# A change to a kernel

A Trainium2 kernel in raw Bass. Each change is traced through the code before it is run; then its result is given, and at the end why.

## The inputs

From the reference program:

~~~python
kernel_name = 'mk_xattn_ffn_d1_seqx_r4_c2f571'
~~~

The reference program's inputs, by name, type and shape:

~~~text
x: float32 [8, 512, 512]
ctx_2048: float32 [8, 64, 512]
itok_Sx4_0_63: int32 [512, 4]
L0_xattn_desc_router: float32 [64, 512]
L0_xattn_W_q: float32 [512, 512]
L0_xattn_b_q: float32 [512]
L0_ffn_Wg: float32 [8, 512]
L0_ffn_W1: float32 [1792, 512]
L0_ffn_W2: float32 [512, 1792]
L0_ffn_W3: float32 [1792, 512]
L0_ffn_A1: float32 [8, 32, 512]
L0_ffn_B1: float32 [8, 1792, 32]
L0_ffn_A2: float32 [8, 32, 1792]
L0_ffn_B2: float32 [8, 512, 32]
L0_ffn_A3: float32 [8, 32, 512]
L0_ffn_B3: float32 [8, 1792, 32]
~~~

## The kernel

This version passes the check below. Parts that the changes do not touch are left out, as marked.

~~~python
import concourse.bass as bass
from concourse import mybir
from contextlib import ExitStack
P = 128
B, S, H, F = 8, 512, 512, 1792
N, TOK = 64, 4
E, R = 8, 32
ER = E * R
KC = H // P
TT = S // P
FC = F // P
PAIRS = FC // 2
# ... lines 13 to 18 left out
PURE = 2 * (FIRST_FINE - MIXED)
FINE = 2 * (B - FIRST_FINE)
HALF = E // 2
# ... lines 22 to 25 left out
SLOT_WIN = ((0, 1, 0, 0, 2, 2, 10, 11), (2, 3, 10, 12, 10, 12, 12, 13))
# ... lines 27 to 31 left out
C_HOT, C_PAIR = 0, 2 * E
C_RW, C_RS, C_NB, C_ID = 2 * E + 4, 2 * E + 6, 2 * E + 7, 2 * E + 8
TABLE = 32
UPB, DNB, LORA = 2 * KC * P, H, 2 * 2 * P
RING = 5
# ... lines 37 to 122 left out
EX = E + 1
WS = N + EX
GROUPS = ((0, 4), (4, 6), (6, 7), (7, 8))
POOLED = 2
GROUP_IN = {hi: g for g, (lo, hi) in enumerate(GROUPS[:-1])}
PAD = 8
def group_of(g):
    lo, hi = GROUPS[g]
# ... lines 131 to 133 left out
def squares_b_at(b):
    return 2 * TT * (b + 2) - 2 if b < B - 2 else TT * (B + b + 1)
# ... lines 136 to 152 left out
def build(nc, io, out):
    def dram(name, shape, dt=f32):
        return nc.dram_tensor(name, shape, dt, kind="Internal").ap()
# ... lines 156 to 160 left out
    hot_scr, rw_scr = dram("hot_scr", (B, C_RW, S), bf16), dram("rw_scr", (B, 2, S))
    with ExitStack() as ctx:
# ... lines 163 to 166 left out
        def sem(name):
            return ctx.enter_context(nc.semaphore(name))
        def bank(name):
            return ctx.enter_context(nc.psum_tensor(name, [P, 512], f32))
        ident = sb("ident", [P, P])
        A_sel = sb("A_sel", [P, 2, 2, KC, 2, P], f32r)
        B2_sel = sb("B2_sel", [P, 2, 2, H], f32r)
        upb, upl = [sb("upb0", [P, 2, 2, H], f32r)], [sb("upl0", [P, 2, 2, 2, P], f32r)]
        acc, tab = [sb("acc0", [P, TT, H])], pair("tab", [P, TT, TABLE])
        xn, xs = pair("xn", [P, H]), sb("xs", [P, KC, S])
        sel_t, hot_t = sb("sel_t", [TABLE, S]), sb("hot_t", [TABLE, S], bf16)
        spread = sb("spread", [2 * E, 4, P], bf16)
# ... lines 179 to 185 left out
        with ExitStack() as early:
            def fr(name, shape, dt=f32):
                return sb(name, shape, dt, early)
            desc_nat, wg_nat, bq_nat = fr("desc_nat", [N, H]), fr("wg_nat", [E, H]), fr("bq_nat", [KC, P])
            wq_nat, bq_col, bq_wide = fr("wq_nat", [P, KC, H]), fr("bq_col", [P, KC]), fr("bq_wide", [P, KC, P])
            desc_t = fr("desc_t", [P, KC, N])
            ctx_t = fr("ctx_t", [P, KC, B * N])
            w_score, cw = fr("w_score", [P, KC, P]), fr("cw", [N, B * EX])
            ctx_in = fr("ctx_in", [N, B, H])
            tok_i, tok_f = fr("tok_i", [P, TT, TOK], i32), fr("tok_f", [P, TT, TOK])
            member, hit = fr("member", [P, TT, N]), fr("hit", [P, TT, N])
            penalty = fr("penalty", [P, TT, N])
            row = [fr(f"row{r}", [P, TT, H]) for r in range(RING)]
# ... lines 199 to 205 stand in the diff
            v_a, ln_a, nt_a = fr("v_a", [P, B, TT]), fr("ln_a", [P, B, TT]), fr("nt_a", [P, B, TT])
            v_b, ln_b, nt_b = fr("v_b", [P, B, TT]), fr("ln_b", [P, B, TT]), fr("nt_b", [P, B, TT])
            rs_a = fr("rs_a", [P, B, TT])
# ... lines 209 to 211 left out
            gp_b, eg_b = fr("gp_b", [P, B, TT]), fr("eg_b", [P, B, TT])
            den, w_two = fr("den", [P, TT, 1]), fr("w_two", [P, TT, 2])
            xg, lg = fr("xg", [P, B, TT, EX]), fr("lg", [P, TT, EX])
# ... lines 215 to 239 left out
            iota_set, iota_exp, iota_cls = fr("iota_set", [P, N]), fr("iota_exp", [P, E]), fr("iota_cls", [P, NCLASS])
# ... lines 241 to 263 left out
        xt_hi, xt_lo = sb("xt_hi", [P, KC, S], f32r), sb("xt_lo", [P, KC, S], f32r)
        am_hi, am_lo = sb("am_hi", [P, 2, 2, 2, S], f32r), sb("am_lo", [P, 2, 2, 2, S], f32r)
        mask = pair("mask", [P, 2, 2, S], bf16)
        rw = sb("rw", [P, 2, S])
        gate0, gate1 = pair("gate0_", [P, S]), pair("gate1_", [P, S])
        p_hi, p_lo = pair("p_hi", [P, S], f32r), pair("p_lo", [P, S], f32r)
        q_hi, q_lo = pair("q_hi", [P, S], f32r), pair("q_lo", [P, S], f32r)
        s_hi, s_lo = pair("s_hi", [P, S], f32r), pair("s_lo", [P, S], f32r)
        s_raw = sb("s_raw", [P, S])
        acc.append(sb("acc1", [P, TT, H]))
        g_acc = sb("g_acc", [P, 2, 2, S])
        def a_nat(m, a):
            return row[3][:, m * 2 + a, :]
        def up_from(c):
            return row[0][:, :, :].rearrange("p i c -> p (i c)")[:, 0:UPB + LORA] if c == 1 else up_nat
        def dn_from(c):
            return row[1][:, :, :].rearrange("p i c -> p (i c)")[:, 0:DNB + ER] if c == 1 else dn_nat
        def b2_nat(k):
            return row[4][:, :, :].rearrange("p i c -> p (i c)")[:, k * ER:(k + 1) * ER]
        xA, xA2, xB, xB2 = bank("xA"), bank("xA2"), bank("xB"), bank("xB2")
# ... lines 284 to 290 stand in the diff
        turn_bank = (dp[0], dp[1], dp[2], dp[0])
        consts, desc_in, wq_in, tok_in = sem("consts"), sem("desc_in"), sem("wq_in"), sem("tok_in")
        a_in, b2_in, wg_in, ctx_in_s = sem("a_in"), sem("b2_in"), sem("wg_in"), sem("ctx_loaded")
        x_in = [sem(f"x_in{r}") for r in range(RING)]
        desc_ready, desc_done = sem("desc_ready"), sem("desc_done")
        sw_ready, sw_done, sum_ready, sum_done = sem("sw_ready"), sem("sw_done"), sem("sum_ready"), sem("sum_done")
        ctx_ready, ctx_done, cw_ready, cw_done = sem("ctx_ready"), sem("ctx_done"), sem("cw_ready"), sem("cw_done")
        order, order_z = sem("order"), sem("order_z")
        sq, ln_done = sem("sq"), sem("ln_done")
# ... lines 300 to 306 stand in the diff
        m2_done, rank_ready, pos_done, scat = sem("m2_done"), sem("rank_ready"), sem("pos_done"), sem("scat")
        cnt_ready, idx_done = sem("cnt_ready"), sem("idx_done")
        small_t, small_hi, small_lo = sem("small_t"), sem("small_hi"), sem("small_lo")
# ... lines 310 to 323 left out
        x1_out, cls_zero = sem("x1_out"), sem("cls_zero")
# ... lines 325 to 339 left out
        xr = io["x"].rearrange("b (i p) h -> b p i h", p=P)
        out_rows = out.rearrange("b s h -> (b s) h")
        @block.sync
        def _(sp):
            def load_x(b):
                r = b % RING
                if b >= RING:
                    sp.wait_ge(x1_out, 16 * (b - RING + 1))
# ... lines 348 to 353 stand in the diff
                    sp.dma_start(up_nat[:, col:col + H], io[name][rows, :]).then_inc(up_one_in if c == 1 else up_nat_in, 16)
                for name, col in (("B1", 2 * H), ("B3", 2 * H + ER)):
                    sp.dma_start(up_nat[:, col:col + ER].rearrange("p (e r) -> p e r", e=E),
                                 io[name][:, rows, :].rearrange("e f r -> f e r")).then_inc(up_one_in if c == 1 else up_nat_in, 16)
            def load_dn_nat(c):
                rows, dn_nat = slice(c * P, (c + 1) * P), dn_from(c)
                sp.dma_start(dn_nat[:, 0:H].rearrange("p (k f) -> p k f", k=KC),
                             io["W2"][:, rows].rearrange("(k p) f -> p k f", p=P)).then_inc(dn_one_in if c == 1 else dn_nat_in, 16)
                sp.dma_start(dn_nat[:, H:H + ER].rearrange("p (a f) -> p a f", a=2),
                             io["A2"].rearrange("e r f -> (e r) f")[:, rows].rearrange("(a p) f -> p a f", p=P))\
# ... lines 364 to 366 left out
            def store_up(c):
# ... lines 368 to 372 left out
                for to, at in ((slice(0, P), slice(0, P)), (slice(P, WRAP), slice(0, WRAP - P))):
# ... lines 374 to 415 left out
            def load_up_lora(b, c):
                j = c % 2
                sp.wait_ge(x3b, b * FC + c - 1)
                for u, s in HALVES:
                    to = flat(up_tile(j, u, s)).rearrange("p s m f -> p (s m f)")
                    if fine(b):
                        src = up_windows[c, bass.ds(window_of(b, u, s), 2), :, :].rearrange("o r x -> (o r) x")
# ... lines 423 to 430 left out
            def load_dn(b, g):
                sp.wait_ge(dp_ready, dp_o(b, g - 1, 0 if ending(b, g) else TT) if g else DP_AT[b])
                for j in range(2):
# ... lines 434 to 436 left out
                    for u, s in HALVES:
                        to = flat(dn_tile(j, u, s)).rearrange("p s c -> p (s c)")
                        if fine(b):
                            src = dnw_scr[2 * g + j, window_of(b, u, s), :, :, :].rearrange("p s r -> p (s r)")
                            sp.dma_start(to[:, 0:P], src).then_inc(dn_in[j], 16)
                        else:
                            sp.dma_start(to, dnl_scr[2 * g + j, tile_of(b, u, s), :, :]).then_inc(dn_in[j], 16)
            def load_selected(b):
# ... lines 445 to 451 left out
                if fine(b):
                    sp.wait_ge(dp_ready, DP_AT[b])
                    for u, s in HALVES:
                        to = flat(B2_sel[:, u, :, :]).rearrange("p s c -> p (s c)")[s * P // 2:(s + 1) * P // 2, :]
                        src = b2_windows[bass.ds(window_of(b, u, s), 2), :, :].rearrange("o r x -> (o r) x")
                        sp.dma_start(to, src).then_inc(bs_in, 16)
            sp.dma_start(wq_nat[:, :, :], io["W_q"].rearrange("(k p) d -> p k d", p=P)).then_inc(wq_in, 16)
            for b in range(RING):
                load_x(b)
                if b == 0:
                    sp.dma_start(ctx_in[:, :, :], io["ctx"].rearrange("b n h -> n b h")).then_inc(ctx_in_s, 16)
# ... lines 463 to 468 left out
            for b in range(B):
                sp.wait_ge(x1_done, TT * (b + 1))
                sp.dma_start(x1_scr[b * S:(b + 1) * S, :].rearrange("(i p) h -> p i h", p=P), row[b % RING][:, :, :])\
# ... lines 472 to 485 stand in the diff
            sp.wait_ge(wt_ready, W_AT[0, 2] + 1)
            load_up_nat(2)
            sp.wait_ge(wt_ready, W_AT[0, 4] + 1)
            load_dn_nat(2)
            sp.wait_ge(small_lo, 6)
# ... lines 491 to 524 left out
        def _(pool):
# ... lines 526 to 535 left out
            def step(ins):
                steps[0] += 1
                ins.then_inc(class_step, 1)
# ... lines 539 to 609 left out
            def gather_rows(b):
                if b:
                    pool.wait_ge(ids_done, b + 1)
                else:
                    pool.wait_ge(x1_out, 16 * B)
# ... lines 615 to 627 left out
            def load_masks(b):
# ... lines 629 to 631 left out
                for s in range(2):
                    for x in range(2):
                        if fine(b):
                            src = hot_scr[b, C_PAIR + 2 * s:C_PAIR + 2 * s + 2, :]
                            pool.dma_start(mask[b % 2][x * P // 2:(x + 1) * P // 2, s, 0, :],
                                           src.unsqueeze(1).to_broadcast([2, R, S])).then_inc(mask_in, 16)
                        else:
                            src = hot_scr[b, s * E + x * HALF:s * E + (x + 1) * HALF, :]
                            pool.dma_start(mask[b % 2][:, s, x, :],
                                           src.unsqueeze(1).to_broadcast([HALF, R, S])).then_inc(mask_in, 16)
# ... lines 642 to 662 left out
            pool.memset(ident[:, :], 0.0).then_inc(consts, 1)
# ... lines 664 to 667 left out
            pool.memset(w_score[:, :, :], 0.0).then_inc(consts, 1)
            pool.memset(tri[:, :], 1.0).then_inc(consts, 1)
            pool.wait_ge(consts, 5)
            pool.memset(w_score[:, :, WS - 1:WS], 1.0 / H).then_inc(consts, 1)
# ... lines 672 to 734 left out
        def _(pe):
            def product(dst, operands, start):
# ... lines 737 to 743 left out
                for y, (lhs, rhs) in enumerate(passes):
                    mm = pe.matmul(dst, lhs, rhs, start=start and y == 0, stop=y == len(passes) - 1,
                                   skip_group_check=True)
                return mm
            def rows_front(b):
                pe.wait_ge(x_in[b % RING], 64 * (b // RING + 1))
                for i in range(TT):
                    if b == 1:
                        pe.wait_ge(ctx_done, i + 1)
                    elif b >= 2:
                        pe.wait_ge(x1_done, TT * (b - 2) + (i + 1))
                    for k in range(KC):
                        mm = pe.transpose(pt[i][:, k * P:(k + 1) * P], row[b % RING][:, i, k * P:(k + 1) * P],
# ... lines 757 to 776 stand in the diff
                if b:
                    pe.wait_ge(wdt_done, b)
                for i in range(TT):
                    mm = pe.transpose(p_wd[0:N, i * P:(i + 1) * P], wd[:, i, :], ident[:, :])
                mm.then_inc(wdt_ready, 1)
            def mixture(b):
                pe.wait_ge(wdt_done, b + 1)
                if b < B - 1:
                    pe.wait_ge(rows_done, TT * (b + 1) + TT)
# ... lines 786 to 788 left out
            def turn_context():
                pe.wait_ge(ctx_in_s, 16)
                pe.wait_ge(rows_done, TT)
                for k in range(KC):
                    for b in range(B):
                        mm = pe.transpose(pt[k][:, b * N:(b + 1) * N], ctx_in[:, b, k * P:(k + 1) * P],
                                          ident[0:N, 0:N])
                    mm.then_inc(ctx_ready, 1)
            def context_products():
                for b in range(B):
                    for k in range(KC):
                        mm = pe.matmul(p_misc[0:N, b * EX:(b + 1) * EX], ctx_t[:, k, b * N:(b + 1) * N],
                                       w_score[:, k, N:WS], start=(k == 0), stop=(k == KC - 1))
                mm.then_inc(cw_ready, 1)
            def mixture_logits(b):
# ... lines 804 to 806 left out
                groups = sum(1 for t in GROUP_IN if t < b)
                if groups:
                    pe.wait_ge(rank_read, groups)
# ... lines 810 to 813 left out
            def ranks(g):
                first, n = group_of(g)
                pe.wait_ge(m2_done, g + 1)
# ... lines 817 to 823 stand in the diff
                pe.matmul(dst, tri[:, :], c3[g][:, PAD:PAD + n, :], start=True, stop=False)
                pe.matmul(dst, ones[:, :], m2[:, first:first + n, :], start=False, stop=True).then_inc(rank_ready, 1)
            pe.wait_ge(consts, 3)
            pe.wait_ge(desc_in, 32)
            for k in range(KC):
                pe.transpose(p_misc[:, k * N:(k + 1) * N], desc_nat[:, k * P:(k + 1) * P], ident[0:N, 0:N])
            pe.transpose(p_misc[:, KC * N:KC * N + KC], bq_nat[:, :], ident[0:KC, 0:KC])
            pe.wait_ge(wg_in, 16)
            for k in range(KC):
                mm = pe.transpose(p_misc[:, 384 + k * E:384 + (k + 1) * E], wg_nat[:, k * P:(k + 1) * P],
                                  ident[0:E, 0:E])
# ... lines 835 to 837 left out
            for d in range(KC):
                for k in range(KC):
                    pe.matmul(p_sc[:, d * N:(d + 1) * N], wq_nat[:, k, d * P:(d + 1) * P], desc_t[:, k, :],
                              start=(k == 0), stop=(k == KC - 1))
            for k in range(KC):
                mm = pe.matmul(p_tok[:, 0:N], bq_wide[:, k, :], desc_t[:, k, :], start=(k == 0), stop=(k == KC - 1))
# ... lines 844 to 846 left out
            for k in range(KC):
                mm = pe.matmul(p_wd[:, 0:N + E], ones[:, :], w_score[:, k, 0:N + E], start=(k == 0),
                               stop=(k == KC - 1))
            mm.then_inc(sum_ready, 1)
            pe.wait_ge(sum_done, 1)
# ... lines 852 to 863 stand in the diff
                mixture(b)
                if b == 0:
# ... lines 866 to 888 stand in the diff
                if u == 2:
                    cols = [2 * H + m * ER + t * P for t in range(2) for m in range(2)]
                else:
                    at = H if u in (1, 4) else 0
                    cols = [at + q * P for q in range(W_WIDTH[u] // P)]
                src = up_from(c) if u < 3 else dn_from(c)
                for n, q in enumerate(cols):
                    mm = pe.transpose(dst[:, n * P:(n + 1) * P], src[:, q:q + P], ident[:, :])
                mm.then_inc(wt_ready, 1)
            for n, (c, u) in enumerate(W_ORDER[:W_FIRST]):
                if c == 1:
                    pe.wait_ge(up_one_in if u < 3 else dn_one_in, 64 if u < 3 else 32)
# ... lines 901 to 910 stand in the diff
                if u == 4 and 6 <= c <= 9:
                    pe.wait_ge(xst_done, TT + c - 5)
                elif u == 4 and c in (2, 10):
# ... lines 914 to 922 left out
                piece(made_in(c, u), u, w_bank(u))
            def turn_rows(b, i, dst):
                pe.wait_ge(xr_done, TT * b + (i + 1))
                for k in range(KC):
                    mm = pe.transpose(dst[:, k * P:(k + 1) * P], xn[i % 2][:, k * P:(k + 1) * P], ident[:, :])
                mm.then_inc(xst_ready, 1)
            def turn_table(b):
                if b:
                    pe.wait_ge(tab_in, 16 * TT * b)
                for i in range(TT):
                    if b == 0:
                        pe.wait_ge(tab_first[i], 16)
                    mm = pe.transpose(fb[0:TABLE, i * P:(i + 1) * P], tab[b % 2][:, i, :], ident[:, :])
# ... lines 936 to 939 left out
            def lora(b, j, m, s, dst):
                if b < MIXED:
                    return product(dst[:, :], [(upl[j][:, t, 0, m, :], upl[j][:, t, 1, m, :], am_hi[:, m, s, t, :],
# ... lines 943 to 957 left out
            def a_tile(b, t):
                dst = dp_tile(dp_a(b, t))
# ... lines 960 to 983 left out
            def down_g(b, g):
                k = dp_pair(b, g)
                for s, t in parts(b):
                    hi, lo = (q_hi, q_lo) if s else (p_hi, p_lo)
                    dst = dp_tile(k)
# ... lines 989 to 1002 left out
            def down_o(b, g, i):
                dst = dp_tile(dp_o(b, g, i))
# ... lines 1005 to 1010 left out
            def finish_o(b, i):
                c = slice(i * P, (i + 1) * P)
                dst = dp[dp_bank(dp_o(b, PAIRS - 1, i))]
# ... lines 1014 to 1039 left out
            def x1_base(b, c):
# ... lines 1041 to 1047 left out
                product(xA[:, :], base(j, 0), True).then_inc(x1base, 1)
            def chunk(b, c):
# ... lines 1050 to 1058 left out
                product(xB[:, :], base(j, 1), True).then_inc(x3base, 1)
# ... lines 1060 to 1075 left out
                lora(b, j, 0, 0, xA).then_inc(x1a, 1)
                lora(b, j, 0, 1, xA2).then_inc(x1b, 1)
# ... lines 1078 to 1080 left out
                lora(b, j, 1, 0, xB).then_inc(x3a, 1)
                lora(b, j, 1, 1, xB2).then_inc(x3b, 1)
# ... lines 1083 to 1085 left out
                    down_os(b, PAIRS - 2)
                weights_at(b, c, 3)
                weights_at(b, c, 4)
            turn_table(0)
# ... lines 1090 to 1095 stand in the diff
            for i in range(TT):
                if i == 3:
                    pe.wait_ge(xt_ready, 1)
                turn_rows(0, i, turn_bank[i])
# ... lines 1100 to 1122 left out
        def _(act):
            squared, logs = [0], [0]
            def squares(src, out):
                n = squared[0]
                if n >= 4:
                    act.wait_ge(sq, n - 3)
                act.activation(junk[n % 4][:, :], src, ACT.Square, accum_out=out).then_inc(sq, 1)
                squared[0] += 1
            def squares_a(b, some):
                act.wait_ge(x_in[b % RING], 64 * (b // RING + 1))
                for i in some:
                    squares(row[b % RING][:, i, :], ssq_a[:, b, i:i + 1])
            def squares_b(b):
                for i in range(TT):
                    act.wait_ge(x1_done, TT * b + (i + 1))
                    squares(row[b % RING][:, i, :], ssq_b[:, b, i:i + 1])
            def inverse_root(b, v, ln, rs, ready, done):
                act.wait_ge(ready, b + 1)
                act.activation(ln[:, b, :], v[:, b, :], ACT.Ln).then_inc(ln_done, 1)
                logs[0] += 1
                act.wait_ge(ln_done, logs[0])
# ... lines 1144 to 1159 stand in the diff
            def take_weights(b):
                act.wait_ge(wdt_ready, b + 1)
                if b:
                    act.wait_ge(cwg_ready, b)
                act.activation(wd_t[:, :], p_wd[0:N, :], ACT.Copy).then_inc(wdt_done, 1)
            act.dma_start(desc_nat[:, :], io["desc"]).then_inc(desc_in, 16)
            act.dma_start(bq_nat[:, :], io["b_q"].rearrange("(k p) -> k p", p=P)).then_inc(desc_in, 16)
            act.dma_start(wg_nat[:, :], io["Wg"]).then_inc(wg_in, 16)
            act.dma_start(tok_i[:, :, :], io["tok"].rearrange("(i p) k -> p i k", p=P)).then_inc(tok_in, 16)
# ... lines 1169 to 1175 stand in the diff
            squares_a(1, (0, 1))
            inverse_root(0, v_a, ln_a, rs_a[:, 0, :], ve_a, rs_a_s)
# ... lines 1178 to 1184 stand in the diff
                    inverse_root(b + 1, v_a, ln_a, rs_a[:, b + 1, :], ve_a, rs_a_s)
                if b + 2 < B:
                    squares_a(b + 2, (0, 1))
                if b:
                    expo(b - 1, gp_b, eg_b, gap_b, eg_b_s, 1.0)
# ... lines 1190 to 1193 left out
                if b + 2 < B:
                    take_rows(b + 2, (2, 3))
                if b < B - 1:
# ... lines 1197 to 1212 stand in the diff
                if c >= 2:
                    act.wait_ge(up_out[j] if u < 3 else dn_out[j], 16 * (UP_STORES if u < 3 else DN_STORES) * (c // 2))
                if u < 2:
                    dst, s = upb[j][:, u, 0, :], src[:, 0:H]
                elif u == 2:
                    dst = upl[j][:, :, 0, :, :]
                    s = src[:, :].rearrange("p (t m c) -> p t m c", t=2, m=2)
                elif u == 3:
                    dst, s = dnb[j][:, 0, :], src[:, 0:DNB]
                else:
                    dst, s = dnl[j][:, :, 0, :], src[:, 0:ER].rearrange("p (t c) -> p t c", t=2)
                act.activation(dst, s, ACT.Copy).then_inc(whi, 1)
            def weights_at(b, c, u):
                if b == 0 and stands(c, u):
                    piece_hi(w_piece(c, u), c + 1 if u < 3 else c, u, w_bank(u))
# ... lines 1228 to 1241 left out
            def take_turned(b, i, src):
# ... lines 1243 to 1245 left out
                act.activation(xs[:, :, i * P:(i + 1) * P], src[:, :].rearrange("p (k t) -> p k t", k=KC), ACT.Copy)\
                   .then_inc(xst_done, 1)
            def take_table(b):
# ... lines 1249 to 1254 left out
                act.activation(hot_t[:, :], fb[0:TABLE, :], ACT.Copy).then_inc(selt_done, 1)
                act.activation(sel_t[:, :], fb[0:TABLE, :], ACT.Copy).then_inc(selt_done, 1)
            def xt_split(b):
                for k in range(KC):
                    act.activation(xt_hi[:, k, :], xs[:, k, :], ACT.Copy).then_inc(xt_hi_done, 1)
            def masked_hi(b):
                units = masked_units(b)
                if fine(b):
                    for t, m, s, x in units:
                        rows = stack(m)[0]
                        act.wait_ge(dp_free, dp_a(b, t) + 1)
                        act.activation(am_hi[rows, m, s, 0, :], xn[t][rows, :], ACT.Copy).then_inc(amh, 1)
                    for t, m, s, x in units:
                        rows, again = stack(m)
                        act.activation(am_hi[again, m, s, 0, :], xn[t][rows, :], ACT.Copy).then_inc(am_two, 1)
                    return
                for n, (t, m, s, x) in enumerate(units):
                    act.wait_ge(am_raw, UNIT_AT[b] + n + 1)
                    act.activation(am_hi[:, m, s, x, :], xn[n % 2][:, :], ACT.Copy).then_inc(amh, 1)
            def highs(b, c):
# ... lines 1275 to 1279 left out
                act.activation(p_hi[j][:, :], gate0[j][:, :], ACT.Copy).then_inc(ph, 1)
                act.wait_ge(q_done, n + 1)
                act.activation(q_hi[j][:, :], gate1[j][:, :], ACT.Copy).then_inc(qh, 1)
# ... lines 1283 to 1287 left out
                act.activation(s_words(b, c)[0], s_raw[:, :], ACT.Copy).then_inc(sh, 1)
# ... lines 1289 to 1300 left out
            def chunk(b, c):
# ... lines 1302 to 1305 left out
                act.activation(xA2[:, :], xA[:, :], ACT.Copy).then_inc(seed1, 1)
# ... lines 1307 to 1310 left out
                act.activation(xB2[:, :], xB[:, :], ACT.Copy).then_inc(seed3, 1)
# ... lines 1312 to 1320 left out
                act.activation(gate0[j][:, :], xA[:, :], ACT.Silu).then_inc(silu0, 1)
                act.wait_ge(x1b, n + 1)
                act.activation(gate1[j][:, :], xA2[:, :], ACT.Silu).then_inc(silu1, 1)
                weights_at(b, c, 2)
                prepare_next(b + 1, c)
                if c != FC - 2 or not late(b):
                    highs(b, c)
                if not soon(b, c):
# ... lines 1329 to 1335 stand in the diff
            for i in range(TT):
                act.wait_ge(xst_ready, i + 1)
                act.activation(xt_hi[:, :, i * P:(i + 1) * P], turn_bank[i][:, :].rearrange("p (k t) -> p k t", k=KC),
                               ACT.Copy).then_inc(xst_done, 1)
# ... lines 1340 to 1342 left out
            for b in range(B):
# ... lines 1344 to 1347 left out
                for x in range(1 if fine(b) else 2):
                    act.wait_ge(g_done, gs_at(b) + (x + 1))
                    act.activation(p_hi[x][:, :], g_acc[:, 0, x, :], ACT.Copy).then_inc(gh, 1)
        @block.vector
        def _(v):
            count = [0]
            def link(ins):
                count[0] += 1
                ins.then_inc(order, 1)
                v.wait_ge(order, count[0])
            def wide(ap, shape):
                return ap.to_broadcast(shape)
            def allowed_sets():
# ... lines 1361 to 1363 left out
                sets = wide(iota_set[:, :].unsqueeze(1), [P, TT, N])
                for k in range(TOK):
                    one = wide(tok_f[:, :, k:k + 1], [P, TT, N])
# ... lines 1367 to 1369 left out
                link(v.tensor_scalar(penalty[:, :, :], member[:, :, :], 1.0, FAR, ALU.subtract, ALU.mult))
            def variance(b, mean, ssq, vv, nt, at, ve):
                link(v.scalar_tensor_tensor(nt[:, b, :], mean, -1.0, mean, ALU.mult, ALU.mult))
                v.wait_ge(sq, at)
                link(v.scalar_tensor_tensor(vv[:, b, :], ssq[:, b, :], 1.0 / H, nt[:, b, :], ALU.mult, ALU.add))
                v.tensor_scalar(vv[:, b, :], vv[:, b, :], EPS, None, ALU.add).then_inc(ve, 1)
            def newton(b, vv, nt, rs, done):
                v.wait_ge(done, b + 1)
# ... lines 1378 to 1392 stand in the diff
                if b:
                    means_b(b - 1)
                for i in range(TT):
                    ins = v.max(top_a[:, i, :], sc[:, i, :])
                link(ins)
                v.tensor_tensor(gp_a[:, b, :], top_a[:, :, 1], top_a[:, :, 0], ALU.subtract).then_inc(gap_a, 1)
                for i in range(TT):
                    ins = v.max_index(ix_a[:, i, :], top_a[:, i, :], sc[:, i, :])
                link(ins)
                link(v.tensor_copy(ixf_a[:, :, :], ix_a[:, :, 0:2]))
            def mixture_weights(b):
                sets = wide(iota_set[:, :].unsqueeze(1), [P, TT, N])
                for s in range(2):
                    v.tensor_tensor(oh[:, s, :, :], sets, wide(ixf_a[:, :, s:s + 1], [P, TT, N]), ALU.is_equal)
# ... lines 1407 to 1411 left out
                for s in range(2):
                    ins = v.tensor_tensor(oh[:, s, :, :], oh[:, s, :, :], wide(w_two[:, :, s:s + 1], [P, TT, N]),
                                          ALU.mult)
                link(ins)
# ... lines 1416 to 1418 left out
            def residual(b):
                x = row[b % RING]
                for i in range(TT):
                    v.wait_ge(mix_ready, TT * b + (i + 1))
                    v.tensor_tensor(x[:, i, :], pt[i][:, :], x[:, i, :], ALU.add).then_inc(x1_done, 1)
            def means_b(b):
                v.wait_ge(cwg_ready, b + 1)
                link(v.tensor_tensor(lg[:, :, :], p_misc[:, 0:TT * EX].rearrange("p (i e) -> p i e", i=TT),
                                     xg[:, b, :, :], ALU.add))
                v.sem_inc(cwg_done, 1)
                variance(b, lg[:, :, E], ssq_b, v_b, nt_b, squares_b_at(b), ve_b)
            def best_experts(b):
                k = b * TT
                rs = tbl[:, k:k + TT, C_RS]
                for i in range(TT):
                    ins = v.max(top_b[:, i, :], lg[:, i, 0:E])
                link(ins)
                for i in range(TT):
                    ins = v.max_index(ix_b[:, i, :], top_b[:, i, :], lg[:, i, 0:E])
# ... lines 1438 to 1441 left out
                v.tensor_tensor(gp_b[:, b, :], gp_b[:, b, :], rs, ALU.mult).then_inc(gap_b, 1)
                link(v.scalar_tensor_tensor(tbl[:, k:k + TT, C_NB], lg[:, :, E], -1.0, rs, ALU.mult, ALU.mult))
            def classes(g):
                k, n = group_of(g)
                every = slice(k, k + n)
                if g == POOLED:
                    v.wait_ge(m2_done, POOLED)
# ... lines 1449 to 1488 left out
            def slot_weights(g):
# ... lines 1490 to 1493 left out
                v.wait_ge(eg_b_s, (k + n) // TT)
# ... lines 1495 to 1503 left out
            def positions(g):
# ... lines 1505 to 1509 left out
                v.sem_inc(rank_read, 1)
# ... lines 1511 to 1532 left out
            def plan():
# ... lines 1534 to 1552 left out
                for w, (lo, hi) in enumerate(((0, 2), (2, 6), (6, 8))):
                    ins = v.tensor_scalar(pure8[:, lo:hi], before8[:, lo:hi], end3[:, w:w + 1], -1.0, ALU.subtract, ALU.mult)
# ... lines 1555 to 1560 left out
            def plan_pure():
# ... lines 1562 to 1565 left out
                for s in range(2):
                    ins = v.tensor_scalar(tsel[:, s, :], sub_no[:, 0:PURE], sum3[:, 2 - s:3 - s], None, ALU.is_ge)
                ins.then_inc(idx_done, 1)
            def plan_fine():
# ... lines 1570 to 1573 left out
                for s in range(2):
# ... lines 1575 to 1579 left out
                    ins = v.tensor_scalar(window[:, s, :], moved[:, 0:FINE], float(SLOT_WIN[s][0]), None, ALU.add)
                ins.then_inc(idx_done, 1)
            v.wait_ge(desc_ready, 1)
            v.tensor_copy(desc_t[:, :, :], p_misc[:, 0:KC * N].rearrange("p (k n) -> p k n", k=KC))
            link(v.tensor_copy(bq_col[:, :], p_misc[:, KC * N:KC * N + KC]))
            v.wait_ge(consts, 6)
            v.tensor_copy(w_score[:, :, N:N + E], p_misc[:, 384:384 + KC * E].rearrange("p (k n) -> p k n", k=KC))
            for k in range(KC):
                ins = v.tensor_scalar(bq_wide[:, k, :], ones[:, :], bq_col[:, k:k + 1], None, ALU.mult)
            ins.then_inc(desc_done, 1)
            allowed_sets()
            v.wait_ge(sw_ready, 1)
            v.tensor_copy(w_score[:, :, 0:N], p_sc[:, 0:KC * N].rearrange("p (k n) -> p k n", k=KC))\
             .then_inc(sw_done, 1)
            v.tensor_tensor(penalty[:, :, :], wide(p_tok[:, 0:N].unsqueeze(1), [P, TT, N]), penalty[:, :, :], ALU.add)\
             .then_inc(bias_used, 1)
            v.wait_ge(sum_ready, 1)
            v.scalar_tensor_tensor(w_score[:, :, 0:N + E], wide(p_wd[:, 0:N + E].unsqueeze(1), [P, KC, N + E]), -1.0 / H,
                                   w_score[:, :, 0:N + E], ALU.mult, ALU.add).then_inc(sum_done, 1)
            v.wait_ge(consts, 16 + len(c3 + pf + pf_p))
            means_a(0)
            for b in range(B):
# ... lines 1602 to 1605 left out
                if b - 1 in GROUP_IN:
                    if GROUP_IN[b - 1] < POOLED:
                        slot_weights(GROUP_IN[b - 1])
                    positions(GROUP_IN[b - 1])
                if b:
# ... lines 1611 to 1618 stand in the diff
            means_b(B - 1)
            positions(2)
            best_experts(B - 1)
            classes(3)
# ... lines 1623 to 1625 left out
            def small_lo_part(u):
                v.wait_ge(small_hi, u + 1)
                if u < 4:
                    at = (slice(None), u // 2, u % 2)
# ... lines 1630 to 1636 stand in the diff
                j = c % 2
                if u < 2:
                    t, s = upb[j][:, u, :, :], src[:, 0:H]
                    h, lo = t[:, 0, :], t[:, 1, :]
                elif u == 2:
                    h, lo = upl[j][:, :, 0, :, :], upl[j][:, :, 1, :, :]
                    s = src[:, :].rearrange("p (t m c) -> p t m c", t=2, m=2)
                elif u == 3:
                    h, lo, s = dnb[j][:, 0, :], dnb[j][:, 1, :], src[:, 0:DNB]
                else:
                    h, lo = dnl[j][:, :, 0, :], dnl[j][:, :, 1, :]
                    s = src[:, 0:ER].rearrange("p (t c) -> p t c", t=2)
                v.tensor_tensor(lo, s, h.bitcast(f32), ALU.subtract).then_inc(wlo, 1)
            def weights_at(b, c, u):
                if b == 0 and stands(c, u):
                    piece_lo(w_piece(c, u), c + 1 if u < 3 else c, u, w_bank(u))
# ... lines 1653 to 1661 left out
            def masked_fine(b):
# ... lines 1663 to 1666 left out
                for n, (t, m, s, x) in enumerate(masked_units(b)):
# ... lines 1668 to 1671 left out
            def masked(b):
# ... lines 1673 to 1684 left out
                for n, (t, m, s, x) in enumerate(units):
                    src = dp[dp_bank(dp_a(b, t))]
# ... lines 1687 to 1711 left out
            def g_adds(b, g):
                for x in range(len(parts(b))):
                    k = dp_pair(b, g) + x
                    v.wait_ge(dp_ready, k + 1)
                    if g:
                        ins = v.tensor_tensor(g_cell(b, x), dp[dp_bank(k)][:, :], g_cell(b, x), ALU.add)
                    else:
                        ins = v.tensor_copy(g_cell(b, x), dp[dp_bank(k)][:, :])
                    ins.then_inc(dp_free, 1)
# ... lines 1721 to 1725 left out
            def lows(b, c):
# ... lines 1727 to 1734 left out
                hi, lo = s_words(b, c)
                v.tensor_tensor(lo, s_raw[:, :], hi.bitcast(f32), ALU.subtract).then_inc(sl, 1)
            def chunk(b, c):
# ... lines 1738 to 1761 left out
                v.tensor_tensor(gate0[j][:, :], xB[:, :], gate0[j][:, :], ALU.mult).then_inc(p_done, 1)
# ... lines 1763 to 1766 left out
                v.tensor_tensor(gate1[j][:, :], xB2[:, :], gate1[j][:, :], ALU.mult).then_inc(q_done, 1)
# ... lines 1768 to 1784 left out
                weights_at(b, c, 4)
                if c == 2 and b < B - 1:
                    take_ids(b + 1)
# ... lines 1788 to 1797 stand in the diff
            for i in range(TT):
                v.wait_ge(xst_done, i + 1)
                at = (slice(None), slice(None), slice(i * P, (i + 1) * P))
# ... lines 1801 to 1806 left out
            for b in range(B):
# ... lines 1808 to 1815 left out
                if fine(b):
                    for s in range(2):
                        for x in range(2):
                            src, to = slice(x * P // 2, (x + 1) * P // 2), slice(s * P // 2, (s + 1) * P // 2)
                            v.tensor_tensor(g_acc[to, int(x != s), 1, :], g_acc[src, s, 0, :], mask[b % 2][src, s, 0, :],
# ... lines 1821 to 1843 left out
def kernel(**inputs):
# ... lines 1845 to 1849 left out
    arrays, io = {}, {}
    for name, short in _INS.items():
        a = _np.ascontiguousarray(inputs[name])
        arrays[f"in_{name}"] = a
        io[short] = nc.dram_tensor(f"in_{name}", a.shape, _mybir.dt.from_np(a.dtype), kind="ExternalInput").ap()
# ... lines 1855 to 1858 left out
~~~

## The check

Each version is built for the chip and then run in the instruction-level simulator with its race detector on. The run must end, and the outputs must be finite and agree with the reference within bounds. A version can fail by a data race, a semaphore race, a deadlock, NaN or inf, wrong values, a read of memory that it has not written, or a refusal by the build. The simulator fills memory that was never written with NaN and refuses most reads of bytes that still belong to an earlier tile.

## Change 1, to the kernel above

~~~diff
--- before.py
+++ after.py
@@ -199,7 +199,7 @@
             tbl = fr("tbl", [P, B * TT, TABLE])
             zeros = fr("zeros", [P, NCLASS * AREA // P * TABLE // 8])
             junk = [fr(f"junk{r}", [P, H]) for r in range(4)]
-            xs_f, sc_t = fr("xs_f", [P, KC, S]), fr("sc_t", [P, S])
+            xs_f = fr("xs_f", [P, KC, S])
             sc, oh = fr("sc", [P, TT, N]), fr("oh", [P, 2, TT, N])
             wd, wd_t = fr("wd", [P, TT, N]), fr("wd_t", [N, S])
             ssq_a, ssq_b = fr("ssq_a", [P, B, TT]), fr("ssq_b", [P, B, TT])
@@ -284,7 +284,8 @@
         dp = [bank(f"dp{i}") for i in range(3)]
         fb = bank("fb")
         pt, p_sc, p_tok, p_wd, p_misc = (xA, xA2, xB, xB2), dp[0], dp[1], dp[2], fb
-        small_bank = (xA, xA2, xB, xB2)
+        small_bank = (xA, xA2, xB, xB2, p_sc, p_tok)
+        score_bank = (p_sc, p_tok)
         rank_bank = (p_misc, p_misc, p_sc, p_tok)
         def w_bank(u):
             return fb if u == 4 else dp[2]
@@ -300,7 +301,7 @@
         ve_a, ve_b, rs_a_s, rs_b_s = sem("ve_a"), sem("ve_b"), sem("rs_a_done"), sem("rs_b_done")
         bias_used, rank_read = sem("bias_used"), sem("rank_read")
         rows_ready, rows_done = sem("rows_ready"), sem("rows_done")
-        sct_ready, sct_done, tok_ready, tok_done = sem("sct_ready"), sem("sct_done"), sem("tok_ready"), sem("tok_done")
+        tok_ready, tok_done = sem("tok_ready"), sem("tok_done")
         gap_a, gap_b, eg_a_s, eg_b_s = sem("gap_a"), sem("gap_b"), sem("eg_a_done"), sem("eg_b_done")
         wd_done, wdt_ready, wdt_done = sem("wd_done"), sem("wdt_ready"), sem("wdt_done")
         mix_ready, x1_done, cwg_ready, cwg_done = sem("mix_ready"), sem("x1_done"), sem("cwg_ready"), sem("cwg_done")
@@ -348,6 +349,16 @@
                     sp.wait_ge(sq, squares_b_at(b - RING))
                 for i in range(TT):
                     sp.dma_start(row[r][:, i, :], xr[b, :, i, :]).then_inc(x_in[r], 16)
+            def load_small():
+                sp.wait_ge(x1_out, 16 * RING)
+                sp.wait_ge(sq, squares_b_at(RING - 1))
+                for m, name in enumerate(("A1", "A3")):
+                    sp.dma_start(row[3][:, m * 2:(m + 1) * 2, :],
+                                 io[name].rearrange("e r h -> (e r) h").rearrange("(a p) h -> p a h", p=P))\
+                      .then_inc(a_in, 16)
+                for k in range(KC):
+                    sp.dma_start(b2_nat(k).rearrange("p (e r) -> p e r", e=E),
+                                 io["B2"][:, k * P:(k + 1) * P, :].rearrange("e p r -> p e r")).then_inc(b2_in, 16)
             def load_up_nat(c):
                 rows, up_nat = slice(c * P, (c + 1) * P), up_from(c)
                 for name, col in (("W1", 0), ("W3", H)):
@@ -472,14 +483,9 @@
                   .then_inc(x1_out, 16)
                 if b + RING < B:
                     load_x(b + RING)
+                if b == RING - 1:
+                    load_small()
             sp.wait_ge(x1_out, 16 * B)
-            for m, name in enumerate(("A1", "A3")):
-                sp.dma_start(row[3][:, m * 2:(m + 1) * 2, :],
-                             io[name].rearrange("e r h -> (e r) h").rearrange("(a p) h -> p a h", p=P))\
-                  .then_inc(a_in, 16)
-            for k in range(KC):
-                sp.dma_start(b2_nat(k).rearrange("p (e r) -> p e r", e=E),
-                             io["B2"][:, k * P:(k + 1) * P, :].rearrange("e p r -> p e r")).then_inc(b2_in, 16)
             sp.wait_ge(sq, squares_b_at(6))
             load_up_nat(1)
             load_dn_nat(1)
@@ -757,20 +763,14 @@
                                           ident[:, :])
                     mm.then_inc(rows_ready, 1)
             def scores(b):
-                for x in range(2):
-                    pe.wait_ge(rows_done, TT * b + 2 * (x + 1))
-                    if b:
-                        pe.wait_ge(sct_done, b)
-                    c = slice(x * 2 * P, (x + 1) * 2 * P)
+                if b >= 2:
+                    pe.wait_ge(tok_done, b - 1)
+                for i in range(TT):
+                    pe.wait_ge(rows_done, TT * b + (i + 1))
+                    dst = score_bank[b % 2][:, i * P:i * P + WS]
                     for k in range(KC):
-                        mm = pe.matmul(p_sc[:, c], w_score[:, k, :], xs_f[:, k, c], start=(k == 0), stop=(k == KC - 1))
-                mm.then_inc(sct_ready, 1)
-            def scores_back(b):
-                pe.wait_ge(sct_done, b + 1)
-                if b:
-                    pe.wait_ge(tok_done, b)
-                for i in range(TT):
-                    mm = pe.transpose(p_tok[:, i * P:(i + 1) * P], sc_t[:, i * P:(i + 1) * P], ident[:, :])
+                        mm = pe.matmul(dst, xs_f[:, k, i * P:(i + 1) * P], w_score[:, k, 0:WS], start=(k == 0),
+                                       stop=(k == KC - 1))
                 mm.then_inc(tok_ready, 1)
             def weights_front(b):
                 pe.wait_ge(wd_done, b + 1)
@@ -817,7 +817,7 @@
                 if g < 2:
                     pe.wait_ge(cwg_done, GROUPS[g][1] + 1)
                 elif g == 2:
-                    pe.wait_ge(sct_done, B)
+                    pe.wait_ge(tok_done, B - 1)
                 else:
                     pe.wait_ge(tok_done, B)
                 dst = rank_bank[g][:, P:P + n * NCLASS]
@@ -852,12 +852,10 @@
             scores(0)
             turn_context()
             pe.wait_ge(bias_used, 1)
-            scores_back(0)
             for b in range(B):
                 if b < B - 1:
                     rows_front(b + 1)
                     scores(b + 1)
-                    scores_back(b + 1)
                 if b - 1 in GROUP_IN:
                     ranks(GROUP_IN[b - 1])
                 weights_front(b)
@@ -866,23 +864,22 @@
                     context_products()
                 mixture_logits(b)
             ranks(2)
+            pe.wait_ge(a_in, 32)
+            pe.wait_ge(x1_done, TT * B)
+            for u in range(4):
+                for k in range(KC):
+                    mm = pe.transpose(small_bank[u][:, k * P:(k + 1) * P], a_nat(u % 2, u // 2)[:, k * P:(k + 1) * P],
+                                      ident[:, :])
+                mm.then_inc(small_t, 1)
             ranks(3)
             pe.wait_ge(wdt_done, B)
             pe.matmul(p_wd[:, 0:NCLASS], ones[:, :], m2[:, B * TT, :], start=True, stop=True)\
               .then_inc(cnt_ready, 1)
-            pe.wait_ge(a_in, 32)
-            for u in range(4):
-                x, m = u // 2, u % 2
-                pe.wait_ge(x1_done, TT * B)
-                for k in range(KC):
-                    mm = pe.transpose(small_bank[u % 4][:, k * P:(k + 1) * P], a_nat(m, x)[:, k * P:(k + 1) * P],
-                                      ident[:, :])
-                mm.then_inc(small_t, 1)
             pe.wait_ge(b2_in, 64)
             for x in range(2):
-                pe.wait_ge(small_lo, x + 1)
+                pe.wait_ge(rank_read, 3 + x)
                 for k in range(KC):
-                    mm = pe.transpose(small_bank[x][:, k * P:(k + 1) * P], b2_nat(k)[:, x * P:(x + 1) * P],
+                    mm = pe.transpose(small_bank[4 + x][:, k * P:(k + 1) * P], b2_nat(k)[:, x * P:(x + 1) * P],
                                       ident[:, :])
                 mm.then_inc(small_t, 1)
             def piece(c, u, dst):
@@ -901,10 +898,10 @@
                 else:
                     pe.wait_ge(up_nat_in if u < 3 else dn_nat_in, 64 if u < 3 else 32)
                 if n < 4:
-                    pe.wait_ge(small_lo, 3 + n)
+                    pe.wait_ge(small_lo, 1 + n)
                 else:
                     pe.wait_ge(wlo, n - 3)
-                piece(c, u, small_bank[(2 + n) % 4])
+                piece(c, u, small_bank[n % 4])
             def weights_at(b, c, u):
                 if b or not stands(c, u):
                     return
@@ -1090,6 +1087,7 @@
             pe.wait_ge(spread_made, 3)
             pe.wait_ge(selt_done, 1)
             pe.wait_ge(wlo, W_FIRST)
+            pe.wait_ge(small_lo, 6)
             for x in range(4):
                 pe.matmul(small_bank[x][:, :], spread[:, x, :], hot_t[0:2 * E, :], start=True, stop=True)\
                   .then_inc(mask_made, 1)
@@ -1144,16 +1142,11 @@
                 act.activation(rs, ln[:, b, :], ACT.Exp, scale=-0.5).then_inc(done, 1)
             def take_rows(b, some):
                 if b:
-                    act.wait_ge(sct_ready, b)
+                    act.wait_ge(tok_ready, b)
                 for i in some:
                     act.wait_ge(rows_ready, TT * b + (i + 1))
                     act.activation(xs_f[:, :, i * P:(i + 1) * P], pt[i][:, :].rearrange("p (k t) -> p k t", k=KC),
                                    ACT.Copy).then_inc(rows_done, 1)
-            def take_scores(b):
-                act.wait_ge(sct_ready, b + 1)
-                if b:
-                    act.wait_ge(tok_ready, b)
-                act.activation(sc_t[:, :], p_sc[:, :], ACT.Copy).then_inc(sct_done, 1)
             def expo(b, gp, eg, ready, done, scale):
                 act.wait_ge(ready, b + 1)
                 act.activation(eg[:, b, :], gp[:, b, :], ACT.Exp, scale=scale).then_inc(done, 1)
@@ -1169,7 +1162,6 @@
             act.preload_act_table_set("natural_log_exp_and_others")
             squares_a(0, range(TT))
             take_rows(0, range(TT))
-            take_scores(0)
             for k in range(KC):
                 act.wait_ge(ctx_ready, k + 1)
                 act.activation(ctx_t[:, k, :], pt[k][:, :], ACT.Copy).then_inc(ctx_done, 1)
@@ -1178,7 +1170,6 @@
             take_rows(1, range(TT))
             expo(0, gp_a, eg_a, gap_a, eg_a_s, SCALE)
             squares_a(1, (2, 3))
-            take_scores(1)
             for b in range(B):
                 take_weights(b)
                 if b < B - 1:
@@ -1197,16 +1188,15 @@
                     expo(b + 1, gp_a, eg_a, gap_a, eg_a_s, SCALE)
                 if b + 2 < B:
                     squares_a(b + 2, (2, 3))
-                    take_scores(b + 2)
-            expo(B - 1, gp_b, eg_b, gap_b, eg_b_s, 1.0)
             for u in range(4):
                 x, m = u // 2, u % 2
                 act.wait_ge(small_t, u + 1)
                 act.activation(A_sel[:, x, m, :, 0, :], small_bank[u][:, :].rearrange("p (k c) -> p k c", k=KC),
                                ACT.Copy).then_inc(small_hi, 1)
+            expo(B - 1, gp_b, eg_b, gap_b, eg_b_s, 1.0)
             for x in range(2):
                 act.wait_ge(small_t, 5 + x)
-                act.activation(B2_sel[:, x, 0, :], small_bank[x][:, :], ACT.Copy).then_inc(small_hi, 1)
+                act.activation(B2_sel[:, x, 0, :], small_bank[4 + x][:, :], ACT.Copy).then_inc(small_hi, 1)
             def piece_hi(n, c, u, src):
                 act.wait_ge(wt_ready, n + 1)
                 j = c % 2
@@ -1329,7 +1319,7 @@
                     weights_at(b, c, 3)
                 weights_at(b, c, 4)
             for n, (c, u) in enumerate(W_ORDER[:W_FIRST]):
-                piece_hi(n, c, u, small_bank[(2 + n) % 4])
+                piece_hi(n, c, u, small_bank[n % 4])
             take_table(0)
             normal_row(0, 0)
             normal_row(0, 1)
@@ -1378,15 +1368,16 @@
                 link(v.scalar_tensor_tensor(nt[:, b, :], rs, -0.5, rs, ALU.mult, ALU.mult))
                 link(v.tensor_tensor(nt[:, b, :], nt[:, b, :], vv[:, b, :], ALU.mult))
                 link(v.scalar_tensor_tensor(rs, nt[:, b, :], 1.5, rs, ALU.add, ALU.mult))
-            seen = p_tok[:, :].rearrange("p (i n) -> p i n", i=TT)
+            def seen(b):
+                return score_bank[b % 2][:, :].rearrange("p (i n) -> p i n", i=TT)
             def means_a(b):
                 v.wait_ge(tok_ready, b + 1)
-                link(v.tensor_copy(xg[:, b, :, :], seen[:, :, N:WS]))
+                link(v.tensor_copy(xg[:, b, :, :], seen(b)[:, :, N:WS]))
                 variance(b, xg[:, b, :, E], ssq_a, v_a, nt_a, squares_a_at(b), ve_a)
             def best_sets(b):
                 newton(b, v_a, nt_a, rs_a[:, b, :], rs_a_s)
                 for i in range(TT):
-                    ins = v.scalar_tensor_tensor(sc[:, i, :], seen[:, i, 0:N], rs_a[:, b, i:i + 1], penalty[:, i, :],
+                    ins = v.scalar_tensor_tensor(sc[:, i, :], seen(b)[:, i, 0:N], rs_a[:, b, i:i + 1], penalty[:, i, :],
                                                  ALU.mult, ALU.add)
                 link(ins)
                 v.sem_inc(tok_done, 1)
@@ -1611,8 +1602,9 @@
                     best_experts(b - 1)
                 if GROUP_IN.get(b, 0) >= POOLED:
                     classes(GROUP_IN[b])
+                residual(b)
+                if GROUP_IN.get(b, 0) >= POOLED:
                     slot_weights(GROUP_IN[b])
-                residual(b)
                 if b == 0:
                     v.wait_ge(cw_ready, 1)
                     v.tensor_copy(cw[:, :], p_misc[0:N, 0:B * EX]).then_inc(cw_done, 1)
@@ -1630,7 +1622,7 @@
                     h, lo = A_sel[at + (slice(None), 0)], A_sel[at + (slice(None), 1)]
                     src = small_bank[u][:, :].rearrange("p (k c) -> p k c", k=KC)
                 else:
-                    h, lo, src = B2_sel[:, u - 4, 0, :], B2_sel[:, u - 4, 1, :], small_bank[u - 4][:, :]
+                    h, lo, src = B2_sel[:, u - 4, 0, :], B2_sel[:, u - 4, 1, :], small_bank[u][:, :]
                 v.tensor_tensor(lo, src, h.bitcast(f32), ALU.subtract).then_inc(small_lo, 1)
             def piece_lo(n, c, u, src):
                 v.wait_ge(whi, n + 1)
@@ -1788,10 +1780,10 @@
             for u in range(6):
                 small_lo_part(u)
             for n, (c, u) in enumerate(W_ORDER[:W_FIRST // 2]):
-                piece_lo(n, c, u, small_bank[(2 + n) % 4])
+                piece_lo(n, c, u, small_bank[n % 4])
             for n, (c, u) in enumerate(W_ORDER[:W_FIRST]):
                 if c == 1:
-                    piece_lo(n, c, u, small_bank[(2 + n) % 4])
+                    piece_lo(n, c, u, small_bank[n % 4])
             for x in range(4):
                 v.wait_ge(mask_made, x + 1)
                 v.tensor_copy(mask[0][:, x // 2, x % 2, :], small_bank[x][:, :]).then_inc(mask_taken, 1)
~~~

### Trace

1. The hunks in order.
- 199: drops `sc_t` (2 KiB per partition) from the early SBUF frame.
- 284: `small_bank` gains `p_sc`, `p_tok` (dp[0], dp[1]); `score_bank` is new.
- 300: drops `sct_ready`, `sct_done`.
- 348, 472: `load_small` moves the A1/A3/B2 loads into row[3], row[4] to trip b = 4.
- 757: `scores` writes token-major [128, 73] blocks and increments `tok_ready`; `scores_back` goes.
- 817: ranks(2) now waits `tok_done` >= 7.
- 852: calls removed.
- 866: A transposes move before ranks(3); B2 uses small_bank[4], [5] behind `rank_read`.
- 901, 1329, 1788: pieces use `small_bank[n % 4]`.
- 1090: adds `pe.wait_ge(small_lo, 6)`.
- 1144 to 1197: ACT loses `take_scores`; `take_rows` waits `tok_ready`; the last `expo` follows the A copies.
- 1378: `seen(b)` picks a bank.
- 1611: `residual` precedes `slot_weights`.
- 1630: B2 source bank.

2. Is the new matmul the same arithmetic? Previously w_score was stationary, then the result was transposed. Now `pe.matmul(dst, xs_f[:, k, i*P:(i+1)*P], w_score[:, k, 0:WS])` gives tokens on 128 partitions and WS = 64 + 9 = 73 columns. Block i starts at column 128i, the last ending at 384 + 73 = 457 of 512. `seen(b)` views [P, 4, 128]; readers take 0:64 and 64:73, all written. Column 72 is the `1.0 / H` memset, 64:72 the Wg columns. Operands are f32 in SBUF and the output is f32 in one PSUM bank, which is legal.

3. Does the start flag of block i+1 harm block i? The Trainium skill's PSUM page says `first_mm` clears bits over the bank, not data. Each block finishes all four k before the next starts, so nothing accumulates into an older block afterwards. The values stay.

4. Reuse of the score banks. scores(0) writes dp[0], which held the `p_sc` setup product; DVE reads that before `sw_done`, and then increments `sum_done` later in its own stream, on which PE waits before scores(0). scores(1) writes dp[1], where `p_tok[:, 0:N]` held the bias; `pe.wait_ge(bias_used, 1)` stands before the loop. scores(2) waits `tok_done` >= 1, so best_sets(0) has finished. scores(5) waits 4, after best_sets(3); scores(7) waits 6, after best_sets(5), the last reader of dp[1]. `link(ins)` precedes `v.sem_inc(tok_done, 1)`, so the reads are complete. means_a(b) precedes its own best_sets(b), whose rs_a needs `ve_a`.

5. xs_f reuse: take_rows(b) waits `tok_ready` >= b, reached on the last matmul of scores(b-1). PE completes matmuls in order, so every earlier read is over. The removed `sct_ready` counted the same event.

6. Front-loop cycle? ACT trip b needs `ve_a` b+2 for inverse_root, hence scores(b+1), hence take_rows(b+1), issued a trip earlier (or before the loop for b = 0). scores(b+1) needs only best_sets(b-1), a weaker demand than the old scores_back(b+1). ACT's removed copy was one fewer link. No cycle appears.

7. Rank banks. ranks(2) writes dp[0] from column 128; its last user is scores(6), and `tok_done` >= 7 covers best_sets(6). scores(7) is in dp[1], and ranks(3) waits 8. GROUP_IN = {4:0, 6:1, 7:2}, and by `rank_bank` ranks(0) and ranks(1) stay in p_misc. Both bounds match the banks.

8. Is `load_small` too early for row[3], row[4]? Images 5, 6, 7 use rows 0, 1, 2, so rows 3 and 4 last hold images 3 and 4. At b = 4 exactly five stores have been issued, and `x1_out` >= 80 is their whole total, so a later store cannot fill the count. squares_b_at(4) = 2·4·6 − 2 = 46; ACT counts 8 before the loop, 8 per trip, then 2 + 4 within trip 4: 8 + 32 + 6 = 46, after squares_b(4). PE transposes precede residual, which precedes the store. All readers are covered.

9. Does that wait block SP for others? Images 5 to 7 were loaded at b = 0, 1, 2. Only stores 5 to 7 follow, and no front-loop work needs those. `a_in` reaches 32 by two DMAs, `b2_in` 64 by four. `load_up_nat(1)` still follows `x1_out` 128 and sq 60, for rows 0 and 1.

10. A transposes write xA, xA2, xB, xB2, which are `pt`. `pe.wait_ge(x1_done, TT * B)` is 32, so residual(7) has read them. Could they delay a needed ranks(3) forever? They need SP and residual(7) only. DVE's residual(7) waits `mix_ready`, from mixture(7), which PE issues before ranks(2). slot_weights(2) needs eg_b_s 7, from expo(6) in ACT trip 7. The moved expo(7) waits gap_b 8; ACT first waits small_t 1 to 4, and PE supplies those before ranks(3). No loop back to DVE closes.

11. B2 transposes: the `rank_read` increments follow positions(0) to positions(3). Value 3 means positions(2) has read dp[0], value 4 means positions(3) has read dp[1]. The body around that increment is left out; it is the same signal mixture_logits uses for p_misc. ACT and DVE both read small_bank[4 + x], with `small_hi` between them.

12. Pieces: n = 0 waits small_lo 1, n = 3 waits 4, so A copy n is out of bank n. n = 4 waits wlo 1, bank 0. PE, ACT and DVE all index n % 4. DVE's `small_lo_part` order 0 to 5 makes the counts exact.

13. Could turn_rows overwrite B2 in dp[0]? `turn_bank[0]` is dp[0], dp[1] next. B2's DVE read is small_lo 5 and 6, and the pieces' waits reach only 4 explicitly. The added `pe.wait_ge(small_lo, 6)` precedes turn_rows; turn_table(0) before it writes fb only. Closed on the page.

14. Dropping `sc_t` moves early tensors after xs_f down 2 KiB beneath the late tensors that reuse the early frame's bytes. Tail buffers such as sc, oh and wd may sit under acc1 or g_acc, first used far later, after DVE and PE have passed many joins. The full layout is left out, so this stays a small residual. Left-out users of `sc_t` or `sct_*` cannot be judged.

15. Forecast: no fault was found. The riskiest new access is the B2 data in dp[0]/dp[1] between the rank reads and turn_rows; `pe.wait_ge(rank_read, 3 + x)` and `pe.wait_ge(small_lo, 6)` close it on both sides. A pass is expected, with the shifted early frame as the remaining doubt.

Verdict before the run: it passes the check (chance of passing: 84 in 100).

### Result

The version passed the check. It also gave the right result on a Trainium2 chip.

## Why change 1 passed

A near version failed with a semaphore race:

~~~text
SemaphoreRace: SP (I-120) waits for semaphore $196 x1_out >= 80, which can be met by SP (I-114) (incremented it to 64), SP (I-116) (incremented it to 80) and also by SP (I-116) (incremented it to 80), SP (I-118) (incremented it to 96): on hardware the wait may pass after either.
~~~

From that version to this one:

~~~diff
--- before.py
+++ after.py
@@ -484,5 +484,5 @@
                 if b + RING < B:
                     load_x(b + RING)
-                if b == RING:
+                if b == RING - 1:
                     load_small()
             sp.wait_ge(x1_out, 16 * B)
~~~

The place that broke in the near version is the early `load_small`, which overwrites `row[3]` and `row[4]` while the stores that read them share one semaphore, `x1_out`. Each store adds 16. At `if b == RING - 1:` the trip is b = 4, so five stores are issued and `sp.wait_ge(x1_out, 16 * RING)` asks for 80, their whole total. The sixth store is issued only after that wait, so no other increment can meet it.

With `if b == RING:` the sixth store precedes the wait. The message shows this: I-116 brings the count to 80, I-118 to 96, and I-120 waits for 80. I-116 and I-118 are likely the stores of images 4 and 5.

The deciding rule comes from the message and agrees with the skill page on DMA: two DMAs in flight on one semaphore can fill a count between them, so 80 would not prove that store 4 has landed. Where their packets run on different DMA engines, the loads could then overwrite `row[4]` during its store; on a chip that is not run.

The squares are kept by `sp.wait_ge(sq, squares_b_at(RING - 1))`, 2·4·6 − 2 = 46.

The trace in hindsight. The forecast was right. Step 8 decided it: "exactly five stores have been issued", 5 · 16 = 80, the line that the near version moves. Step 15 named the B2 data in dp[0]/dp[1] as the riskiest new access; the near version broke at `load_small` instead.

One step overstates. Step 6 says scores(b+1) "needs only best_sets(b-1)"; it also waits `rows_done` at `TT * b + (i + 1)` for its own image, as the step's own link to take_rows(b+1) implies, and scores(1) waits no `tok_done`. The no-cycle finding stands.

Step 11 rests on left-out lines: the call of positions(3) and the reads before `v.sem_inc(rank_read, 1)` are not printed. Step 12 rests on `W_ORDER`, and step 14 leaves the layout open. The pass settles these for the simulator, and the chip run gave the right result.

To carry over. When a load that reuses a buffer is moved among DMAs that share one completion semaphore, count the increments issued before its wait: the threshold must equal their full total, unless each further increment is ordered after the counted ones, as one more store in flight without that order makes the wait ambiguous.
